# A change to a kernel

A Trainium2 kernel in raw Bass. Each change is traced through the code before it is run; then its result is given, and at the end why.

## The inputs

From the reference program:

~~~python
kernel_name = 'mk_xattn_ffn_d1_seqx_r4_17b2b6'
~~~

The reference program's inputs, by name, type and shape:

~~~text
x: float32 [1, 2048, 256]
ctx_1024: float32 [1, 1601, 256]
L0_xattn_w1: float32 [256, 1024]
L0_xattn_b1: float32 [1024]
L0_xattn_w2: float32 [1024, 256]
L0_xattn_b2: float32 [256]
L0_xattn_g1: float32 [256]
L0_xattn_beta1: float32 [256]
L0_xattn_g2: float32 [256]
L0_xattn_beta2: float32 [256]
L0_xattn_g3: float32 [256]
L0_xattn_beta3: float32 [256]
L0_ffn_wg: float32 [8, 256]
L0_ffn_w1: float32 [8, 512, 256]
L0_ffn_w3: float32 [8, 512, 256]
L0_ffn_w2: float32 [8, 256, 512]
~~~

## The kernel

This version passes the check below. Parts that the changes do not touch are left out, as marked.

~~~python
import numpy as np
import concourse.bass as bass
from concourse import mybir
from contextlib import ExitStack
F32, F16, U32, I32 = mybir.dt.float32, mybir.dt.float16, mybir.dt.uint32, mybir.dt.int32
ALU = mybir.AluOpType
ACT = mybir.ActivationFunctionType
X = mybir.AxisListType.X
P = 128
S, D = 2048, 256
L = 1601
DFF = 1024
NE, NI = 8, 512
TOP = 2
NT = S // P
KD = D // P
NZ = -(-L // P)
ZR = L - (NZ - 1) * P
KF = DFF // P
KI = NI // P
CH = 4 * P
TB = 4
NB = NT // TB
def full_tiles(blocks):
    return -(-(blocks * TB * TOP * P - NE * (P - 1)) // P)
PHASES = ((NB - 2, 0, full_tiles(NB - 2)),
          (NB - 1, full_tiles(NB - 2), full_tiles(NB - 1)),
          (NB, full_tiles(NB - 1), (TOP * S + NE * (P - 1)) // P))
EPS = 1e-5
WS = 64.0
SM = float(D) ** -0.5
MASKED = -60000.0
NP = KD * 2 + KI * D // CH
NJ = (TOP * S + NE * (P - 1)) // P
BL = NT
LISTS = (NE - 1) * BL + NJ
PW = 832
PARTS = ((0, 0), (0, 1), (1, 0))
def xattn_ffn_moe(nc, x, z, zT, w1, w2, wgT, we, b1, rows, out):
    with ExitStack() as ctx:
        def sb(name, shape, dt=F32):
            return ctx.enter_context(nc.sbuf_tensor(name, shape, dt))
        def sem(name):
            return ctx.enter_context(nc.semaphore(name))
        hrow = nc.dram_tensor("hrow", (S + P, 2 * D), F16, kind="Internal").ap()
        lists = nc.dram_tensor("lists", (LISTS * P, 2), U32, kind="Internal").ap()
        ident = sb("ident", [P, P])
# ... lines 48 to 67 left out
        NA = NE * NP * 2 * CH
# ... lines 69 to 87 left out
        ybT = ph[:, 0:2048].rearrange("p (a k c) -> p a k c", a=2, k=KD)
# ... lines 89 to 129 left out
        def inside(buf, at, shape, dt=F32):
            n = int(np.prod(shape[1:]))
            v = buf[:].rearrange("p a b -> p (a b)")[:, at:at + n].bitcast(dt)
            names = " ".join("abc"[:len(shape) - 1])
            return v.rearrange(f"p ({names}) -> p {names}", **{k: d for k, d in zip("abc", shape[1:])})
# ... lines 135 to 148 left out
        ps = [ctx.enter_context(nc.psum_tensor(f"ps{n}", [P, CH], F32)) for n in range(8)]
        psT = ps[4:6]
# ... lines 151 to 163 left out
        sm = {n: sem(n) for n in names}
        def wide(n, a=None):
            return (lambda q: stage[:, q, :n]) if a is None else \
                   (lambda q: stage[:, q, :n].rearrange("p (a n) -> p a n", a=a))
        pieces = []
# ... lines 169 to 172 left out
                       zs[:ZR, 1, NZ - 1, :], 1.0))
        for k in range(KD):
            for a, b in ((0, L // 2), (L // 2, L)):
                pieces.append((zT[k * P:(k + 1) * P, a:b], wide(b - a), zTs[:, 0, k, a:b], zTs[:, 1, k, a:b], 1.0))
        for k in range(KD):
            for a in range(0, DFF, CH):
                pieces.append((w1[k * P:(k + 1) * P, a:a + CH], wide(CH), w1s[:, 0, k, a:a + CH],
                               w1s[:, 1, k, a:a + CH], WS))
        for k in range(0, KF, 2):
            pieces.append((w2[k * P:(k + 2) * P, :].rearrange("(a p) d -> p a d", p=P), wide(2 * D, 2),
                           w2s[:, 0, k:k + 2, :], w2s[:, 1, k:k + 2, :], WS))
        pieces.append((wgT.rearrange("(k p) e -> p k e", p=P), wide(KD * NE, KD), wgs[:, 0], wgs[:, 1], WS))
        def expert_piece(n):
            return (we[n, :, :] if isinstance(n, int) else we[bass.ds(n, 1), :, :].rearrange("a p c -> p (a c)"),
                    wide(CH), ew[:, n, 0, :], ew[:, n, 1, :], WS)
        N_SELF = 2 * NT - 6
        first = 2 * NP
        for n in range(first, first + N_SELF - len(pieces)):
            pieces.append(expert_piece(n))
        second = n + 1
        assert first >= FREE0
        LAST = 2 * NP - 1
        assert second - 1 + NT - 1 < FREE1
        rest = list(range(second + NT - 1, NE * NP))
        def wait(eng, name, n):
            eng.wait_ge(sm[name], n)
        def split_load(sp, piece, g, q):
            sp.wait_ge(sm["st_lo"], g - 1) if not (isinstance(g, int) and g < 2) else None
            sp.dma_start(piece[1](q), piece[0]).then_inc(sm[f"stage_in{q}"], 16)
        def split_hi(act_, piece, g, q):
            act_.wait_ge(sm[f"stage_in{q}"], 8 * (g - q) + 16)
            nc.scalar.activation(piece[2], piece[1](q), ACT.Copy, scale=piece[4]).then_inc(sm["st_hi"], 1)
        def split_lo(dve, piece, g, q):
            dve.wait_ge(sm["st_hi"], g + 1)
            nc.vector.scalar_tensor_tensor(piece[3], piece[1](q), piece[4], piece[2], ALU.mult,
                                           ALU.subtract).then_inc(sm["st_lo"], 1)
        def split_cross(fn, eng, s):
            if isinstance(s, int) and s > LAST:
                g = N_SELF + LAST + s
                fn(eng, expert_piece(s + (second - 1)), g, g % 2)
                return
            if isinstance(s, int) and s == 0:
                fn(eng, expert_piece(0), N_SELF, 0)
                return
            fn(eng, expert_piece(s), 2 * s + (N_SELF - 1), 1)
            fn(eng, expert_piece(s + (second - 1)), 2 * s + N_SELF, 0)
        G_FF = N_SELF + LAST + NT
        per = -(-len(rest) // NB)
        def split_ff(fn, eng, j, some=None):
            for m, n in enumerate(rest[j * per:(j + 1) * per]):
                g = G_FF + j * per + m
                if some is None or m in some:
                    fn(eng, expert_piece(n), g, g % 2)
        def bridge_dve():
            nc.vector.memset(bridge[:, 0:1], 0.0)
        def bridge_pool(col):
            nc.gpsimd.tensor_tensor(bridge[:, col:col + 1], expo[:, 0:1], expo[:, 0:1], ALU.mult)
        def chunk_of(i):
            return -(-(i + 1) // 4)
        EARLY = 4
        S_CH = [0]
        for i in range(NT):
            S_CH.append(S_CH[-1] + chunk_of(i))
        C_CH = -(-L // CH)
        CW = [CH] * (C_CH - 1) + [L - CH * (C_CH - 1)]
        L0_STATS = {0: 2, 2: 3}
        L0_NORM = {1: 2, 3: 3}
        L0_TRANS = {0: 1, 2: 2, 4: 3}
        L0_VLO = {1: 1, 3: 2, 5: 3}
        SPLITS = [0, 0, 1, 1] + [2] * (NT - 4)
        RANKS2_AT, H_AT, LOGITS_AT, RANKS_AT = 2, 4, 6, 8
        E_LOOP = RANKS_AT + 2
        LOOP = (2, NT - 4)
        block = ctx.enter_context(nc.Block())
        def store_x1(sp, j):
            wait(sp, "n_x1", j + 1)
            sp.dma_start(out[j * TB * P:(j + 1) * TB * P, :].rearrange("(m p) d -> p m d", p=P),
                         y[:, j * TB:(j + 1) * TB, :]).then_inc(sm["x1_out"], 16)
        def store_h(sp, j):
            wait(sp, "m_hlo", j + 1)
            sp.dma_start(hrow[j * TB * P:(j + 1) * TB * P, :].rearrange("(m p) c -> p m c", p=P),
                         hs.rearrange("p m a d -> p m (a d)")).then_inc(sm["h_out"], 16)
        @block.sync
        def _(sp):
            def load_x(b, name):
                sp.dma_start(xin[:, b % 2], x[b * TB * P:(b + 1) * TB * P, :].rearrange("(m p) d -> p m d", p=P)
                             ).then_inc(sm[name + str(b % 2)], 16)
            for b in range(NB):
                sp.dma_start(y[:, b * TB:(b + 1) * TB, :],
# ... lines 262 to 286 left out
            def load_rec(n, q):
                at = sp.value_load(tab[0:1, 1, bass.ds(n, 1)], min_val=0, max_val=LISTS - 1)
                sp.dma_start(rec[:, n, :], lists[bass.ds(at * P, P), :]).then_inc(sm[f"rec_in{q}"], 16)
# ... lines 290 to 319 left out
        def _(pool):
# ... lines 321 to 334 left out
            def l0_rstd(b):
                wait(pool, "l0_var", b + 1)
                g.tensor_tensor(rstd4[:], veps4[:], expo[:], ALU.pow).then_inc(sm["l0_rstd"], 1)
            def l0_vlo(b):
                wait(pool, "l0_vhi", b + 1)
                g.tensor_tensor(yv[:, 1, b * TB:(b + 1) * TB, :], y[:, b * TB:(b + 1) * TB, :],
                                yv[:, 0, b * TB:(b + 1) * TB, :], ALU.subtract).then_inc(sm["l0_vlo"], 1)
            l0_rstd(0)
            l0_rstd(1)
# ... lines 344 to 359 left out
            def ln_rstd(pre, i, q):
                pool.wait_ge(sm[pre + "var"], i + 1)
                g.tensor_tensor(rstd[:, q, :], veps[:, q, :], expo[:, 0:1], ALU.pow).then_inc(sm[pre + "rstd"], 1)
            def ln_affine(pre, i, q, row):
                pool.wait_ge(sm[pre + "nrm"], i + 1)
                g.tensor_tensor(nrm[:, q, :], nrm[:, q, :], vec[:, row, :], ALU.mult).then_inc(sm[pre + "gam"], 1)
                pool.wait_ge(sm[pre + "gam"], i + 1)
                if not isinstance(i, int):
                    bridge_pool(1)
                g.tensor_tensor(y[:, i, :], nrm[:, q, :], vec[:, row + 1, :], ALU.add).then_inc(sm[pre + "y"], 1)
            def q_stage(t, q):
                if not (isinstance(t, int) and t < 2):
                    pool.wait_ge(sm["c_qtr"], t - 1)
                    if not isinstance(t, int):
                        bridge_pool(2)
                g.tensor_copy(qst[:, q, :], y[:, t, :]).then_inc(sm["c_qst"], 1)
# ... lines 376 to 391 left out
            def c_step(i, q):
                if not isinstance(i, int) or i + 3 < NT:
                    q_stage(i + 3, 1 - q)
                ln_rstd("c_", i, q)
                ln_affine("c_", i, q, 2)
# ... lines 397 to 404 left out
            def bc(row, n=TB):
                return vec[:, row, :].unsqueeze(1).broadcast_to([P, n, D])
            def blk(j):
                return y[:, j * TB:(j + 1) * TB, :]
            def x_beta(j):
                wait(pool, f"x2_in{j % 2}", 16 * (j // 2 + 1))
                g.tensor_tensor(xin[:, j % 2], xin[:, j % 2], bc(1), ALU.add).then_inc(sm["f_xb"], 1)
            def y_b2(j):
                wait(pool, "f_ytr", j + 1)
                g.tensor_tensor(blk(j), blk(j), bc(4), ALU.add).then_inc(sm["n_yb"], 1)
            def rstd_of(pre, j):
                wait(pool, pre + "var", j + 1)
                g.tensor_tensor(rstd4[:], veps4[:], expo[:], ALU.pow).then_inc(sm[pre + "rstd"], 1)
            def scatter(j, ms):
                wait(pool, "r_slot", j + 1)
                wait(pool, "r_rec", TOP * (j + 1))
                for m in ms:
                    for c in range(TOP):
                        t = j * TB + m
                        g.indirect_dma_start(lists, bass.IndirectOffsetOnAxis(slots[:, c, t:t + 1], 0),
                                             recs[:, t, c, :], None).then_inc(sm["rec_out"], 16)
# ... lines 426 to 442 left out
            def phase_of(n):
                return [p for p, (_, n0, n1) in enumerate(PHASES) if n0 <= n < n1][0]
            def rows_of(p):
                return PHASES[p][0] * TB * P if p < 2 else S + P
            def gather(n):
                if n >= 2:
                    wait(pool, "e_xtr", n - 1)
                p = phase_of(n)
                wait(pool, "h_out", 16 * PHASES[p][0])
                wait(pool, f"rec_in{n % 4}", 16 * (n // 4 + 1))
                g.indirect_dma_start(xg[:, n % 2, :], None, hrow[:rows_of(p), :],
                                     bass.IndirectOffsetOnAxis(rec[:, n, 0:1], 0)).then_inc(sm[f"e_x{n % 2}"], 16)
            def add(n):
                p = phase_of(n)
                wait(pool, "x1_out", 16 * PHASES[p][0])
                wait(pool, "e_y", n + 1)
                if n:
                    wait(pool, "e_add", 16 * n)
                g.indirect_dma_start(out[:rows_of(p), :], bass.IndirectOffsetOnAxis(rec[:, n, 0:1], 0),
                                     ys[:, n % 2, :], None, compute_op=ALU.add).then_inc(sm["e_add"], 16)
            def recs_loaded(p):
                for q in range(4):
                    wait(pool, f"rec_in{q}", 16 * ((PHASES[p][2] - q + 3) // 4))
# ... lines 466 to 482 left out
        def _(act_):
            a = nc.scalar
            def copy(o, i):
                return a.activation(o, i, ACT.Copy)
            def l0_his(b):
                for k in range(KD):
                    wait(act_, "l0_tr", KD * b + k + 1)
                    copy(yT[:, 0, k, b * TB:(b + 1) * TB, :],
                         ps[2 + k][:].rearrange("p (m t) -> p m t", m=TB)).then_inc(sm["l0_hi"], 1)
                copy(yv[:, 0, b * TB:(b + 1) * TB, :], y[:, b * TB:(b + 1) * TB, :]).then_inc(sm["l0_vhi"], 1)
            def exps(pre, q, count, c, w):
                act_.wait_ge(sm[pre + "bias"], count)
                a.activation(prob[:, q, c * CH:c * CH + w], ps[c][:, :w], ACT.Exp, bias=nbias[:, q, :], scale=SM,
                             accum_out=esum[:, q, c:c + 1]).then_inc(sm[pre + "exp"], 1)
            def q_hi(t, q, k):
                act_.wait_ge(sm["c_qtr"], t + 1)
                copy(qT[:, q, 0, :, :], psT[k][:, P:P + D].rearrange("p (k t) -> p k t", k=KD)).then_inc(sm["c_qhi"], 1)
            def c_exps(t, q, c):
                exps("c_", q, t + 1, c, CW[c])
            grp = [0]
            def s_his(i, g):
                n = min(4, i + 1 - 4 * g)
                grp[0] += 1
                wait(act_, "s_tr", grp[0])
                copy(probT[:, i % 2, 0, 4 * g:4 * g + n, :],
                     psT[(grp[0] - 1) % 2][:, :n * P].rearrange("p (k t) -> p k t", k=n)).then_inc(sm["s_hi"], 1)
            def s_exps(i, c):
                exps("s_", i % 2, i + 1, c, min(CH, (i + 1) * P - c * CH))
# ... lines 511 to 534 left out
            def c_his(i, q, g, nxt2=False):
                act_.wait_ge(sm["c_tr"], 4 * i + g + 1)
                if nxt2:
                    act_.wait_ge(sm["c_qtr"], i + 3)
                n = 4 if g < 3 else 1
                r = P if g < 3 else ZR
                copy(probT[:r, q, 0, 4 * g:4 * g + n, :],
                     psT[g % 2][:r, :n * P].rearrange("p (k t) -> p k t", k=n)).then_inc(sm["c_hi"], 1)
            def c_step(i, q, nxt=True, nxt2=True):
                c_his(i, q, 0)
                c_his(i, q, 1)
                c_his(i, q, 2)
                if nxt:
                    for c in range(C_CH):
                        c_exps(i + 1, 1 - q, c)
                c_his(i, q, 3, nxt2)
                if nxt2:
                    q_hi(i + 2, q, 1)
                split_cross(split_hi, act_, i)
            for i in range(LOOP[0]):
                c_step(i, i % 2)
            with act_.Fori(LOOP[0], LOOP[1] - 1, 2) as i:
                c_step(i, 0)
                c_step(i + 1, 1)
            for i in range(LOOP[1], NT - 1):
                c_step(i, i % 2, i + 1 < NT, i + 2 < NT)
            def y_hi(j):
                wait(act_, "f_ytr", j + 1)
                for k in range(KD):
                    copy(ybT[:, 0, k, :], psT[k][:]).then_inc(sm["f_yhi"], 1)
            def relu(j, f):
                n = j * KF + f
                wait(act_, "f_up", n + 1)
                a.activation(hidT[:, 0, f, :], ps[f % 2][:], ACT.Relu, bias=b1c[:, f:f + 1], scale=1.0 / WS)
                if n >= 4:
                    wait(act_, "f_lo", n - 3)
                a.activation(hid[:, f % 4, :], ps[f % 2][:], ACT.Relu, bias=b1c[:, f:f + 1],
                             scale=1.0 / WS).then_inc(sm["f_hi"], 1)
            def h_hi(j):
                wait(act_, "m_h", TB * (j + 1))
                if j:
                    wait(act_, "h_out", 16 * j)
                copy(hs[:, :, 0, :], h4).then_inc(sm["m_hhi"], 1)
            def h_copy(j):
                wait(act_, "h_tr", j + 1)
                for n in range(2):
                    copy(hT[:, 2 * n:2 * n + 2].rearrange("p m a k c -> p (m a k c)"),
                         ps[2 + n][:].bitcast(F16)).then_inc(sm["h_cp"], 1)
            def gates(j):
                wait(act_, "r_dl", j + 1)
                a.activation(ex[:], dl[:], ACT.Exp).then_inc(sm["r_exp"], 1)
            wait(act_, "b1_in", 16)
            y_hi(0)
            i = NT - 1
            c_his(i, i % 2, 0)
            c_his(i, i % 2, 1)
            relu(0, 0)
            relu(0, 1)
            c_his(i, i % 2, 2)
            c_his(i, i % 2, 3)
            relu(0, 2)
            relu(0, 3)
            split_cross(split_hi, act_, i)
            for j in range(NB):
                for f in range(0 if j else EARLY, KF):
                    relu(j, f)
                    if j > 1 and f == 1:
                        gates(j - 2)
                if j + 1 < NB:
                    y_hi(j + 1)
                split_ff(split_hi, act_, j, (0, 1))
                if j:
                    h_hi(j - 1)
                split_ff(split_hi, act_, j, (2, 3))
                if j:
                    h_copy(j - 1)
            def x_copy(n, q):
                act_.wait_ge(sm["e_xtr"], n + 1)
                copy(xT[:, q, :, :].rearrange("p b c -> p (b c)"), psO[q][:, D:].bitcast(F16)).then_inc(sm["e_xcp"], 1)
            def silu(n, q):
                act_.wait_ge(sm["e_up"], n + 1)
                a.activation(sil[:, q, :], ps[2 * q][:], ACT.Silu, scale=1.0 / WS).then_inc(sm["e_sil"], 1)
            def act_hi(n, q):
                act_.wait_ge(sm["e_tr"], n + 1)
                copy(actT[:, q, 0, :, :].rearrange("p k t -> p (k t)"), psT[q][:]).then_inc(sm["e_ahi"], 1)
            def e_step(n, q, nxt=True):
                silu(n, q)
                act_hi(n - 1, 1 - q)
                if nxt:
                    x_copy(n + 1, 1 - q)
# ... lines 625 to 644 left out
        def _(pe):
            t = nc.tensor
            def mm3(o, lhs, rhs, first, last):
                for n, (a, b) in enumerate(PARTS):
                    r = t.matmul(o, lhs(a), rhs(b), start=first and n == 0, stop=last and n == 2)
                return r
            def l0_trans(b):
                if b:
                    wait(pe, "l0_lo", KD * b)
                for m in range(TB):
                    wait(pe, "l0_nrm", TB * b + m + 1)
                    for k in range(KD):
                        r = t.transpose(ps[2 + k][:, m * P:(m + 1) * P], y[:, b * TB + m, k * P:(k + 1) * P], ident[:])
                        if m == TB - 1:
                            r.then_inc(sm["l0_tr"], 1)
            wait(pe, "consts", 9)
            l0_trans(0)
            def q_trans(i, q, k):
                pe.wait_ge(sm["c_qst"], i + 1)
                for m in range(KD):
                    r = t.transpose(psT[k][:, (m + 1) * P:(m + 2) * P], qst[:, q, m * P:(m + 1) * P], ident[:])
                r.then_inc(sm["c_qtr"], 1)
            def c_scores(i, q, cs, first=False):
                if 0 in cs:
                    pe.wait_ge(sm["c_qlo"], i + 1)
                for c in cs:
                    if not first:
                        pe.wait_ge(sm["c_exp"], 4 * i + (c - 3))
                    w = CW[c]
                    for k in range(KD):
                        r = mm3(ps[c][:, :w], lambda a: qT[:, q, a, k, :],
                                lambda b: zTs[:, b, k, c * CH:c * CH + w], k == 0, k == KD - 1)
                    r.then_inc(sm["c_scores"], 1)
# ... lines 678 to 709 left out
            def s_pv(i, g):
                wait(pe, "s_lo", S_CH[i] + g + 1)
                if g == 0:
                    wait(pe, "l0_vlo", i // TB + 1)
                    if i >= 2:
                        wait(pe, "s_u", i - 1)
                for m in range(4 * g, min(4 * g + 4, i + 1)):
                    r = mm3(psO[i % 2][:, :D], lambda a: probT[:, i % 2, a, m, :], lambda b: yv[:, b, m, :],
                            m == 0, m == i)
                if 4 * g + 4 >= i + 1:
                    r.then_inc(sm["s_pv"], 1)
            s_scores(0, (0,))
            for i in range(NT):
# ... lines 723 to 737 left out
                for g in range(ng):
                    s_pv(i, g)
                    if g == 0 and ng > 3:
                        s_trans(i, 3)
                if i in L0_TRANS:
                    l0_trans(L0_TRANS[i])
                if i == NT - 2:
                    wait(pe, "s_lo", grp[0])
                    q_trans(0, 0, 0)
                    q_trans(1, 1, 1)
            def c_trans(i, q, g):
                if g >= 2 or not (isinstance(i, int) and i == 0):
                    pe.wait_ge(sm["c_lo"], 4 * i + g - 1)
                else:
                    pe.wait_ge(sm["s_lo"], S_CH[NT])
                if isinstance(i, int) and i == NT - 1 and g == 0:
                    pe.wait_ge(sm["f_ylo"], KD)
                if g == 1 and not (isinstance(i, int) and i == 0):
                    pe.wait_ge(sm["c_qlo"], min(i + 2, NT) if isinstance(i, int) else i + 2)
                if g == 0:
                    pe.wait_ge(sm["c_exp"], 4 * i + 4)
                for m in range(4 * g, min(4 * g + 4, NZ)):
                    r_ = P if m < NZ - 1 else ZR
                    r = t.transpose(psT[g % 2][:r_, (m % 4) * P:(m % 4 + 1) * P],
                                    prob[:, q, m * P:m * P + r_], ident[:])
                r.then_inc(sm["c_tr"], 1)
            def c_pv(i, q, g):
                pe.wait_ge(sm["c_lo"], 4 * i + g + 1)
                if g == 0:
                    if isinstance(i, int) and i < 2:
                        pe.wait_ge(sm["s_u"], NT - 1 + i)
                    else:
                        pe.wait_ge(sm["c_u"], i - 1)
                for m in range(4 * g, min(4 * g + 4, NZ)):
                    r_ = P if m < NZ - 1 else ZR
                    r = mm3(psO[q][:, :D], lambda a: probT[:r_, q, a, m, :], lambda b: zs[:r_, b, m, :],
                            m == 0, m == NZ - 1)
                if g == 3:
                    r.then_inc(sm["c_pv"], 1)
            def c_step(i, q, nxt=True, nxt2=True):
                c_trans(i, q, 0)
                c_trans(i, q, 1)
                if nxt:
                    c_scores(i + 1, 1 - q, (0, 1))
                c_trans(i, q, 2)
                if nxt:
                    c_scores(i + 1, 1 - q, (2, 3))
                c_pv(i, q, 0)
                c_trans(i, q, 3)
                if nxt2:
                    q_trans(i + 2, q, 1)
                c_pv(i, q, 1)
                c_pv(i, q, 2)
                c_pv(i, q, 3)
            for i in range(LOOP[0]):
                c_step(i, i % 2)
            with pe.Fori(LOOP[0], LOOP[1] - 1, 2) as i:
                c_step(i, 0)
                c_step(i + 1, 1)
            for i in range(LOOP[1], NT - 1):
                c_step(i, i % 2, i + 1 < NT, i + 2 < NT)
            def y_trans(j):
                wait(pe, "c_y", TB * (j + 1))
                wait(pe, "c_lo", 4 * (NT if j else NT - 1))
                if j:
                    wait(pe, "f_ylo", KD * j)
                for k in range(KD):
                    for m in range(TB):
                        r = t.transpose(psT[k][:, m * P:(m + 1) * P], y[:, j * TB + m, k * P:(k + 1) * P], ident[:])
                r.then_inc(sm["f_ytr"], 1)
            def ups(j, fs):
                wait(pe, "f_ylo", KD * (j + 1))
                for f in fs:
                    if j > 1 and f == 2:
                        ranks(j - 2)
                        if j == NB - 1:
                            counts(0)
                    if KF * j + f >= 2:
                        wait(pe, "f_hi", KF * j + f - 1)
                    for k in range(KD):
                        r = mm3(ps[f % 2][:], lambda a: w1s[:, a, k, f * P:(f + 1) * P], lambda b: ybT[:, b, k, :],
                                k == 0, k == KD - 1)
                    r.then_inc(sm["f_up"], 1)
            def down(j, m):
                n = j * TB + m
                if n >= 2:
                    wait(pe, "n_u", n - 1)
                for f in range(KF):
                    if m == 0:
                        wait(pe, "f_lo", KF * j + f + 1)
                    r = mm3(psO[m % 2][:, :D], lambda a: hidT[:, a, f, m * P:(m + 1) * P], lambda b: w2s[:, b, f, :],
                            f == 0, f == KF - 1)
                r.then_inc(sm["f_down"], 1)
            def h_trans(j):
                wait(pe, "m_hlo", j + 1)
                if j:
                    wait(pe, "r_rk", j)
                    wait(pe, "r_used", max(0, j - (NB - 3))) if j > NB - 3 else None
                for m in range(TB):
                    for a in range(2):
                        for k in range(KD):
                            c = ((m % 2) * 2 * KD + a * KD + k) * P
                            r = t.transpose(ps[2 + m // 2][:].bitcast(F16)[:, c:c + P],
                                            hs[:, m, a, k * P:(k + 1) * P], ident16[:])
                r.then_inc(sm["h_tr"], 1)
            def logits(j):
                wait(pe, "h_cp", 2 * (j + 1))
                for m in range(TB):
                    for k in range(KD):
                        r = mm3(ps[2][:, m * NE:(m + 1) * NE], lambda a: hT[:, m, a, k, :], lambda b: wgs[:, b, k, :],
                                k == 0, k == KD - 1)
                r.then_inc(sm["r_logit"], 1)
            def ranks(j):
                wait(pe, "consts", 19)
                wait(pe, "r_cho", j + 1)
                for m in range(TB):
                    n = j * TB + m
                    o = ps[3][:, m * NE:(m + 1) * NE]
                    r = t.matmul(o, tri[:], cho[:, n, :], start=True, stop=n == 0)
                    for b in range(n):
                        r = t.matmul(o, ones[:], cho[:, b, :], start=False, stop=b == n - 1)
                r.then_inc(sm["r_rank"], 1)
            def counts(p):
                tiles = PHASES[p][0] * TB
                for n in range(tiles):
                    r = t.matmul(ps[2][:, CH - NE:], ones[:], cho[:, n, :], start=n == 0, stop=n == tiles - 1)
                r.then_inc(sm["r_count"], 1)
            y_trans(0)
            i = NT - 1
            c_trans(i, i % 2, 0)
            c_trans(i, i % 2, 1)
            wait(pe, "st_lo", N_SELF)
            ups(0, (0, 1))
            c_trans(i, i % 2, 2)
            c_pv(i, i % 2, 0)
            c_trans(i, i % 2, 3)
            ups(0, (2, 3))
            for g in (1, 2, 3):
                c_pv(i, i % 2, g)
            for j in range(NB):
                ups(j, range(0 if j else EARLY, KF))
                if not j:
                    wait(pe, "c_u", NT)
                if j + 1 < NB:
                    y_trans(j + 1)
                down(j, 0)
                down(j, 1)
                down(j, 2)
                if j:
                    h_trans(j - 1)
                down(j, 3)
                if j:
                    logits(j - 1)
            def x_trans(n, q):
                pe.wait_ge(sm[f"e_x{q}"], 8 * (n - q) + 16)
                if not (isinstance(n, int) and n < 4):
                    pe.wait_ge(sm["e_y"], n - 3)
                for b in range(2 * KD):
                    r = t.transpose(psO[q][:, D:].bitcast(F16)[:, b * P:(b + 1) * P], xg[:, q, b * P:(b + 1) * P],
                                    ident16[:])
                r.then_inc(sm["e_xtr"], 1)
            def e_ups(n, q):
                at = pe.value_load(tab[0:1, 0, bass.ds(n, 1)], min_val=0, max_val=(NE - 1) * NP)
                pe.wait_ge(sm["e_xcp"], n + 1)
                if not (isinstance(n, int) and n < 2):
                    pe.wait_ge(sm["e_act"], n - 1)
                for h in range(2):
                    for k in range(KD):
                        r = mm3(ps[2 * q + h][:], lambda a: xT[:, q, a * KD + k, :],
                                lambda b: ew[:, at + (k * 2 + h), b, :], k == 0, k == KD - 1)
                r.then_inc(sm["e_up"], 1)
            def e_trans(n, q):
                pe.wait_ge(sm["e_act"], n + 1)
                if not (isinstance(n, int) and n < 2):
                    pe.wait_ge(sm["e_alo"], n - 1)
                for k in range(KI):
                    r = t.transpose(psT[q][:, k * P:(k + 1) * P], act[:, q, k * P:(k + 1) * P], ident[:])
                r.then_inc(sm["e_tr"], 1)
            def e_downs(n, q, nxt=2):
                at = pe.value_load(tab[0:1, 0, bass.ds(n, 1)], min_val=0, max_val=(NE - 1) * NP)
                pe.wait_ge(sm["e_alo"], n + 1)
                if nxt:
                    pe.wait_ge(sm["e_xcp"], n + 1 + nxt)
                for k in range(KI):
                    r = mm3(psO[q][:, :D], lambda a: actT[:, q, a, k, :],
                            lambda b: ew[:, at + (2 * KD + k // 2), b, (k % 2) * D:(k % 2 + 1) * D],
                            k == 0, k == KI - 1)
                r.then_inc(sm["e_down"], 1)
# ... lines 926 to 936 left out
            x_trans(2, 0)
            def e_step(n, q, nxt=True, between=None, banks=None):
                if banks:
                    banks()
                e_ups(n, q)
                e_trans(n - 1, 1 - q)
                if between:
                    between()
                if nxt:
                    x_trans(n + 1, 1 - q)
                e_downs(n - 2, q)
            def routed(j):
                ranks(j)
                counts(j - (NB - 3))
            def routing_read(j):
                wait(pe, "r_rk", j + 1)
                wait(pe, "r_used", j - (NB - 3) + 1)
# ... lines 954 to 967 left out
        def _(dve):
            v = nc.vector
            links = [0]
            def link(ins):
                links[0] += 1
                ins.then_inc(sm["chain"], 1)
                dve.wait_ge(sm["chain"], links[0])
            def normalise(pre, src, q, i):
                dve.wait_ge(sm[pre + "rstd"], i + 1)
                v.tensor_scalar(nrm[:, q, :], src, mv[:, q, 0:1], rstd[:, q, :], ALU.subtract,
                                ALU.mult).then_inc(sm[pre + "nrm"], 1)
            def aggregate4(pre, b):
                for m in range(TB):
                    v.bn_aggr(mv4[:, m, :], stat4[:, m, :]).then_inc(sm[pre + "agg"], 1)
                wait(dve, pre + "agg", TB * (b + 1))
                v.tensor_scalar(veps4[:], mv4[:, :, 1], EPS, None, ALU.add).then_inc(sm[pre + "var"], 1)
            def normalise4(pre, src, dst, b, done):
                wait(dve, pre + "rstd", b + 1)
                for m in range(TB):
                    v.tensor_scalar(dst(m), src(m), mv4[:, m, 0:1], rstd4[:, m:m + 1], ALU.subtract,
                                    ALU.mult).then_inc(sm[done], 1)
            def l0_stats(b, parts=(0, 1)):
                if 0 in parts:
                    wait(dve, f"x_in{b}", 16)
                    for m in range(TB):
                        v.bn_stats(stat4[:, m, :], y[:, b * TB + m, :]).then_inc(sm["l0_stat"], 1)
                if 1 in parts:
                    wait(dve, "l0_stat", TB * (b + 1))
                    if b:
                        wait(dve, "l0_nrm", TB * b)
                    aggregate4("l0_", b)
            def l0_norm(b):
                tile = lambda m: y[:, b * TB + m, :]
                normalise4("l0_", tile, tile, b, "l0_nrm")
            def l0_los(b):
                for k in range(KD):
                    wait(dve, "l0_hi", KD * b + k + 1)
                    v.tensor_tensor(yT[:, 1, k, b * TB:(b + 1) * TB, :],
                                    ps[2 + k][:].rearrange("p (m t) -> p m t", m=TB),
                                    yT[:, 0, k, b * TB:(b + 1) * TB, :], ALU.subtract).then_inc(sm["l0_lo"], 1)
            l0_stats(0)
            l0_stats(1, (0,))
# ... lines 1010 to 1012 left out
            def maxes(pre, q, c, w, scores):
                dve.wait_ge(sm[pre + "scores"], scores)
                v.tensor_reduce(cmax[:, q, c:c + 1], ps[c][:, :w], X, ALU.max).then_inc(sm[pre + "cmax"], 1)
            def bias(pre, q, n, i, count):
                dve.wait_ge(sm[pre + "cmax"], count)
                v.tensor_reduce(nmax[:, q, :], cmax[:, q, :n], X, ALU.max, negate=True).then_inc(sm[pre + "nmax"], 1)
                dve.wait_ge(sm[pre + "nmax"], i + 1)
                v.tensor_scalar(nbias[:, q, :], nmax[:, q, :], SM, None, ALU.mult).then_inc(sm[pre + "bias"], 1)
            def sums(pre, q, n, i, count):
                dve.wait_ge(sm[pre + "exp"], count)
                v.tensor_reduce(rsum[:, q, :], esum[:, q, :n], X, ALU.add).then_inc(sm[pre + "rsum"], 1)
                dve.wait_ge(sm[pre + "rsum"], i + 1)
                v.reciprocal(rinv[:, q, :], rsum[:, q, :]).then_inc(sm[pre + "rinv"], 1)
            def residual(pre, i, q):
                dve.wait_ge(sm[pre + "rinv"], i + 1)
                dve.wait_ge(sm[pre + "pv"], i + 1)
                v.scalar_tensor_tensor(u[:, q, :], psO[q][:, :D], rinv[:, q, :], y[:, i, :], ALU.mult,
                                       ALU.add).then_inc(sm[pre + "u"], 1)
            def row_stats(pre, i, q):
                dve.wait_ge(sm[pre + "u"], i + 1)
                v.bn_stats(stat[:, q, :], u[:, q, :]).then_inc(sm[pre + "stat"], 1)
            def row_aggr(pre, i, q):
                dve.wait_ge(sm[pre + "stat"], i + 1)
                if not isinstance(i, int):
                    bridge_dve()
                v.bn_aggr(mv[:, q, :], stat[:, q, :]).then_inc(sm[pre + "agg"], 1)
            def row_var(pre, i, q):
                dve.wait_ge(sm[pre + "agg"], i + 1)
                v.tensor_scalar(veps[:, q, :], mv[:, q, 1:2], EPS, None, ALU.add).then_inc(sm[pre + "var"], 1)
            ROWS = (residual, row_stats, row_aggr, row_var)
            def between(ones_, others):
                for n in range(max(len(ones_), len(others))):
                    for part in (ones_, others):
                        if n < len(part):
                            part[n]()
            def q_lo(t, q, k):
                dve.wait_ge(sm["c_qhi"], t + 1)
                v.tensor_tensor(qT[:, q, 1, :, :], psT[k][:, P:P + D].rearrange("p (k t) -> p k t", k=KD),
                                qT[:, q, 0, :, :], ALU.subtract).then_inc(sm["c_qlo"], 1)
            def c_max(i, q, c):
                maxes("c_", q, c, CW[c], 4 * i + c + 1)
            def c_bias(i, q):
                bias("c_", q, C_CH, i, 4 * i + 4)
            grp = [0]
            def s_los(i, g):
                n = min(4, i + 1 - 4 * g)
                grp[0] += 1
                wait(dve, "s_hi", grp[0])
                k = (grp[0] - 1) % 2
                v.tensor_tensor(probT[:, i % 2, 1, 4 * g:4 * g + n, :],
                                psT[k][:, :n * P].rearrange("p (k t) -> p k t", k=n),
                                probT[:, i % 2, 0, 4 * g:4 * g + n, :], ALU.subtract).then_inc(sm["s_lo"], 1)
            def s_max(i, c):
                maxes("s_", i % 2, c, min(CH, (i + 1) * P - c * CH), S_CH[i] + c + 1)
            def s_bias(i):
                bias("s_", i % 2, chunk_of(i), i, S_CH[i + 1])
            def s_norm(i):
                if i >= 2:
                    wait(dve, "s_y", i - 1)
                normalise("s_", u[:, i % 2, :], i % 2, i)
# ... lines 1073 to 1078 left out
            v.tensor_scalar(fill[:, :, 0], fill[:, :, 0], P - 1, S, ALU.bitwise_and,
                            ALU.bitwise_or).then_inc(sm["fill_made"], 1)
            def later(f, *args):
                return lambda: f(*args)
            for i in range(NT):
# ... lines 1084 to 1110 left out
                if i == NT - 2:
                    q_lo(0, 0, 0)
                    q_lo(1, 1, 1)
            def c_los(i, q, g, nxt2=False):
                n = 4 if g < 3 else 1
                r = P if g < 3 else ZR
                dve.wait_ge(sm["c_hi"], 4 * i + g + 1)
                if nxt2:
                    dve.wait_ge(sm["c_qhi"], i + 3)
                v.tensor_tensor(probT[:r, q, 1, 4 * g:4 * g + n, :],
                                psT[g % 2][:r, :n * P].rearrange("p (k t) -> p k t", k=n),
                                probT[:r, q, 0, 4 * g:4 * g + n, :], ALU.subtract).then_inc(sm["c_lo"], 1)
            def c_norm(i, q):
                if isinstance(i, int) and i < 2:
                    wait(dve, "s_y", NT - 1 + i)
                else:
                    dve.wait_ge(sm["c_y"], i - 1)
                normalise("c_", u[:, q, :], q, i)
            def c_step(i, q, nxt=True, nxt2=True):
                c_los(i, q, 0)
                c_los(i, q, 1)
                before = ("s_", NT - 1) if isinstance(i, int) and i == 0 else ("c_", i - 1)
                maxs = [later(c_max, i + 1, 1 - q, c) for c in range(C_CH)] if nxt else []
                maxs.insert(2, later(c_los, i, q, 2))
                if nxt:
                    maxs.append(later(c_bias, i + 1, 1 - q))
                between(maxs, [later(f, *before, 1 - q) for f in ROWS])
                sums("c_", q, C_CH, i, 4 * i + 4)
                if isinstance(i, int) and i == 0:
                    s_norm(NT - 1)
                else:
                    c_norm(i - 1, 1 - q)
                c_los(i, q, 3, nxt2)
                if nxt2:
                    q_lo(i + 2, q, 1)
                split_cross(split_lo, dve, i)
            for i in range(LOOP[0] + 2):
                c_step(i, i % 2)
            with dve.Fori(LOOP[0] + 2, LOOP[1] - 1, 2) as i:
                c_step(i, 0)
                c_step(i + 1, 1)
            for i in range(LOOP[1], NT - 1):
                c_step(i, i % 2, i + 1 < NT, i + 2 < NT)
            def y_lo(j):
                for k in range(KD):
                    wait(dve, "f_yhi", KD * j + k + 1)
                    v.tensor_tensor(ybT[:, 1, k, :], psT[k][:], ybT[:, 0, k, :], ALU.subtract).then_inc(sm["f_ylo"], 1)
            def hid_lo(j, f):
                wait(dve, "f_hi", KF * j + f + 1)
                v.tensor_tensor(hidT[:, 1, f, :], hid[:, f % 4, :], hidT[:, 0, f, :],
                                ALU.subtract).then_inc(sm["f_lo"], 1)
            def out_tile(j, m):
                n = j * TB + m
                wait(dve, "f_down", n + 1)
                wait(dve, "n_yb", j + 1)
                v.scalar_tensor_tensor(u4[:, m, :], psO[m % 2][:, :D], 1.0 / WS, y[:, n, :], ALU.mult,
                                       ALU.add).then_inc(sm["n_u"], 1)
                wait(dve, "n_u", n + 1)
                v.bn_stats(stat4[:, m, :], u4[:, m, :]).then_inc(sm["n_stat"], 1)
            def out_moments(j):
                wait(dve, "n_stat", TB * (j + 1))
                aggregate4("n_", j)
            def centre(j):
                for m in range(TB):
                    r = v.scalar_tensor_tensor(u4[:, m, :], u4[:, m, :], mv4[:, m, 0:1], vec[:, 0, :],
                                               ALU.subtract, ALU.mult)
                r.then_inc(sm["n_cen"], 1)
            def first_out(j):
                wait(dve, "n_rstd", j + 1)
                wait(dve, "n_cen", j + 1)
                wait(dve, "f_xb", j + 1)
                for m in range(TB):
                    r = v.scalar_tensor_tensor(y[:, j * TB + m, :], u4[:, m, :], rstd4[:, m:m + 1],
                                               xin[:, j % 2, m, :], ALU.mult, ALU.add)
                r.then_inc(sm["n_x1"], 1)
            def x1_stats(j):
                wait(dve, "n_x1", j + 1)
                for m in range(TB):
                    v.bn_stats(stat4[:, m, :], y[:, j * TB + m, :]).then_inc(sm["m_stat"], 1)
            def x1_aggr(j):
                wait(dve, "m_stat", TB * (j + 1))
                aggregate4("m_", j)
            def h_norm(j):
                normalise4("m_", lambda m: y[:, j * TB + m, :], lambda m: h4[:, m, :], j, "m_h")
            def h_lo(j):
                wait(dve, "m_hhi", j + 1)
                v.tensor_tensor(hs[:, :, 1, :], h4, hs[:, :, 0, :], ALU.subtract).then_inc(sm["m_hlo"], 1)
            recf = recs[:].bitcast(F32)
            def choose(j):
# ... lines 1200 to 1208 left out
                link(r)
                v.tensor_tensor(dl[:], top[:, :, 1], top[:, :, 0], ALU.subtract).then_inc(sm["r_dl"], 1)
                link(v.tensor_copy(topf[:], topi[:, :, 0:TOP]))
                for c in range(TOP):
# ... lines 1213 to 1216 left out
            def weigh(j):
                b = slice(j * TB, (j + 1) * TB)
                wait(dve, "r_exp", j + 1)
                link(v.tensor_scalar(den[:], ex[:], 1.0, WS, ALU.add, ALU.mult))
                v.reciprocal(recf[:, b, 0, 1], den[:]).then_inc(sm["r_rec"], 1)
                wait(dve, "r_rec", TOP * j + 1)
                v.tensor_tensor(recf[:, b, 1, 1], ex[:], recf[:, b, 0, 1], ALU.mult).then_inc(sm["r_rec"], 1)
            def place(j):
                wait(dve, "r_rank", j + 1)
                v.tensor_tensor(slot, ps[3][:, :TB * NE].rearrange("p (m e) -> p m e", m=TB),
                                ebase[:].unsqueeze(1).broadcast_to([P, TB, NE]), ALU.add).then_inc(sm["r_rk"], 1)
                wait(dve, "r_rk", j + 1)
                for c in range(TOP):
                    link(v.tensor_tensor(prod, slot, oh[:, c], ALU.mult))
                    link(v.tensor_reduce(slotf[:, c, :], prod, X, ALU.add))
                v.tensor_copy(slots[:, :, j * TB:(j + 1) * TB], slotf[:]).then_inc(sm["r_slot"], 1)
            def table_counts(p):
                wait(dve, "r_count", p + 1)
                cut = cuts if p == 2 else cutf
                v.tensor_tensor(used, ps[2][:, CH - NE:].unsqueeze(2).broadcast_to([P, NE, NT]),
                                cut[:].unsqueeze(1).broadcast_to([P, NE, NT]), ALU.is_gt).then_inc(sm["r_used"], 1)
                wait(dve, "r_used", p + 1)
            def table(p):
# ... lines 1240 to 1252 left out
                if p:
                    link(v.tensor_tensor(more[:, :n], taken[:, 1:], taken[:, :n], ALU.subtract))
                    link(v.tensor_tensor(skip[:, :n], skip[:, :n], more[:, :n], ALU.add))
                link(v.tensor_tensor(ju, pa, skip[:, :n].unsqueeze(1).broadcast_to([P, nj, n]), ALU.mult))
                v.tensor_reduce(tabf[:, 1, at], ju, X, ALU.add)
                link(v.tensor_reduce(tabf[:, 0, at], pa, X, ALU.add))
                link(v.tensor_scalar(tab[:, 0, at], tabf[:, 0, at], float(NP), None, ALU.mult))
                if p:
                    v.scalar_tensor_tensor(tab[:, 1, at], tabf[:, 1, at], taken[:, 0:1], jot[:, :nj], ALU.add,
                                           ALU.add).then_inc(sm["r_tab"], 1)
                else:
                    v.tensor_tensor(tab[:, 1, at], tabf[:, 1, at], jot[:, :nj], ALU.add).then_inc(sm["r_tab"], 1)
                if p < 2:
                    wait(dve, "r_tab", p + 1)
                    link(v.tensor_tensor(more[:], rem[:], icum[:], ALU.subtract))
                    link(v.tensor_scalar(more[:], more[:], float(nj), 0.0, ALU.add, ALU.max))
                    if p:
                        link(v.tensor_tensor(more[:], more[:], rem[:], ALU.min))
                        link(v.tensor_tensor(taken[:], taken[:], more[:], ALU.add))
                    else:
                        link(v.tensor_tensor(taken[:], more[:], rem[:], ALU.min))
            y_lo(0)
            i, q = NT - 1, (NT - 1) % 2
            c_los(i, q, 0)
            c_los(i, q, 1)
            for f in ROWS:
                f("c_", i - 1, 1 - q)
            hid_lo(0, 0)
            hid_lo(0, 1)
            c_los(i, q, 2)
            sums("c_", q, C_CH, i, 4 * i + 4)
            c_norm(i - 1, 1 - q)
            c_los(i, q, 3)
            hid_lo(0, 2)
            hid_lo(0, 3)
            split_cross(split_lo, dve, i)
            for f in ROWS:
                f("c_", i, q)
            c_norm(i, q)
            for j in range(NB):
                for f in range(0 if j else EARLY, KF):
                    hid_lo(j, f)
                    if j:
                        if f == 0:
                            centre(j - 1)
                        if f == 1:
                            first_out(j - 1)
                        if f == 2 and j > 1:
                            weigh(j - 2)
                            place(j - 2)
                            if j == NB - 1:
                                table_counts(0)
# ... lines 1305 to 1308 left out
                if j + 1 < NB:
                    y_lo(j + 1)
                else:
                    table(0)
# ... lines 1313 to 1327 left out
            def gated(n, q):
                dve.wait_ge(sm["e_sil"], n + 1)
                v.scalar_tensor_tensor(act[:, q, :], ps[2 * q + 1][:], 1.0 / WS, sil[:, q, :], ALU.mult,
                                       ALU.mult).then_inc(sm["e_act"], 1)
            def act_lo(n, q):
                dve.wait_ge(sm["e_ahi"], n + 1)
                v.tensor_tensor(actT[:, q, 1, :, :].rearrange("p k t -> p (k t)"), psT[q][:],
                                actT[:, q, 0, :, :].rearrange("p k t -> p (k t)"), ALU.subtract).then_inc(sm["e_alo"], 1)
            def weighted(n, q):
                dve.wait_ge(sm["e_down"], n + 1)
                if not (isinstance(n, int) and n < 2):
                    dve.wait_ge(sm["e_add"], 16 * n - 16)
                v.tensor_scalar(ys[:, q, :], psO[q][:, :D], rec.bitcast(F32)[:, n, 1:2], None,
                                ALU.mult).then_inc(sm["e_y"], 1)
            def e_step(n, q):
                gated(n, q)
                act_lo(n - 1, 1 - q)
                weighted(n - 2, q)
# ... lines 1346 to 1378 left out
def kernel(**inputs):
# ... lines 1380 to 1400 left out
    args = [nc.dram_tensor(k, v.shape, mybir.dt.from_np(v.dtype), kind="ExternalInput").ap()
            for k, v in arrays.items()]
    out = nc.dram_tensor("out", (S + P, D), F32, kind="ExternalOutput").ap()
# ... lines 1404 to 1407 left out
~~~

## The check

Each version is built for the chip and then run in the instruction-level simulator with its race detector on. The run must end, and the outputs must be finite and agree with the reference within bounds. A version can fail by a data race, a semaphore race, a deadlock, NaN or inf, wrong values, a read of memory that it has not written, or a refusal by the build. The simulator fills memory that was never written with NaN and refuses most reads of bytes that still belong to an earlier tile.

## Change 1, to the kernel above

~~~diff
--- before.py
+++ after.py
@@ -185,7 +185,7 @@
         def expert_piece(n):
             return (we[n, :, :] if isinstance(n, int) else we[bass.ds(n, 1), :, :].rearrange("a p c -> p (a c)"),
                     wide(CH), ew[:, n, 0, :], ew[:, n, 1, :], WS)
-        N_SELF = 2 * NT - 6
+        N_SELF = 2 * NT - 4
         first = 2 * NP
         for n in range(first, first + N_SELF - len(pieces)):
             pieces.append(expert_piece(n))
@@ -239,10 +239,12 @@
         L0_NORM = {1: 2, 3: 3}
         L0_TRANS = {0: 1, 2: 2, 4: 3}
         L0_VLO = {1: 1, 3: 2, 5: 3}
-        SPLITS = [0, 0, 1, 1] + [2] * (NT - 4)
+        SPLITS = [0, 0] + [2] * (NT - 2)
         RANKS2_AT, H_AT, LOGITS_AT, RANKS_AT = 2, 4, 6, 8
         E_LOOP = RANKS_AT + 2
         LOOP = (2, NT - 4)
+        def psY(j):
+            return psT if j else ps[2:4]
         block = ctx.enter_context(nc.Block())
         def store_x1(sp, j):
             wait(sp, "n_x1", j + 1)
@@ -561,7 +563,7 @@
             def y_hi(j):
                 wait(act_, "f_ytr", j + 1)
                 for k in range(KD):
-                    copy(ybT[:, 0, k, :], psT[k][:]).then_inc(sm["f_yhi"], 1)
+                    copy(ybT[:, 0, k, :], psY(j)[k][:]).then_inc(sm["f_yhi"], 1)
             def relu(j, f):
                 n = j * KF + f
                 wait(act_, "f_up", n + 1)
@@ -584,17 +586,15 @@
                 wait(act_, "r_dl", j + 1)
                 a.activation(ex[:], dl[:], ACT.Exp).then_inc(sm["r_exp"], 1)
             wait(act_, "b1_in", 16)
-            y_hi(0)
             i = NT - 1
             c_his(i, i % 2, 0)
             c_his(i, i % 2, 1)
-            relu(0, 0)
-            relu(0, 1)
+            y_hi(0)
             c_his(i, i % 2, 2)
             c_his(i, i % 2, 3)
-            relu(0, 2)
-            relu(0, 3)
             split_cross(split_hi, act_, i)
+            for f in range(EARLY):
+                relu(0, f)
             for j in range(NB):
                 for f in range(0 if j else EARLY, KF):
                     relu(j, f)
@@ -750,8 +750,6 @@
                     pe.wait_ge(sm["c_lo"], 4 * i + g - 1)
                 else:
                     pe.wait_ge(sm["s_lo"], S_CH[NT])
-                if isinstance(i, int) and i == NT - 1 and g == 0:
-                    pe.wait_ge(sm["f_ylo"], KD)
                 if g == 1 and not (isinstance(i, int) and i == 0):
                     pe.wait_ge(sm["c_qlo"], min(i + 2, NT) if isinstance(i, int) else i + 2)
                 if g == 0:
@@ -798,12 +796,14 @@
                 c_step(i, i % 2, i + 1 < NT, i + 2 < NT)
             def y_trans(j):
                 wait(pe, "c_y", TB * (j + 1))
-                wait(pe, "c_lo", 4 * (NT if j else NT - 1))
                 if j:
+                    wait(pe, "c_lo", 4 * NT)
                     wait(pe, "f_ylo", KD * j)
+                else:
+                    wait(pe, "c_exp", 4 * NT)
                 for k in range(KD):
                     for m in range(TB):
-                        r = t.transpose(psT[k][:, m * P:(m + 1) * P], y[:, j * TB + m, k * P:(k + 1) * P], ident[:])
+                        r = t.transpose(psY(j)[k][:, m * P:(m + 1) * P], y[:, j * TB + m, k * P:(k + 1) * P], ident[:])
                 r.then_inc(sm["f_ytr"], 1)
             def ups(j, fs):
                 wait(pe, "f_ylo", KD * (j + 1))
@@ -862,18 +862,19 @@
                 for n in range(tiles):
                     r = t.matmul(ps[2][:, CH - NE:], ones[:], cho[:, n, :], start=n == 0, stop=n == tiles - 1)
                 r.then_inc(sm["r_count"], 1)
-            y_trans(0)
             i = NT - 1
             c_trans(i, i % 2, 0)
             c_trans(i, i % 2, 1)
+            y_trans(0)
+            c_pv(i, i % 2, 0)
+            c_trans(i, i % 2, 2)
+            c_pv(i, i % 2, 1)
+            c_trans(i, i % 2, 3)
             wait(pe, "st_lo", N_SELF)
             ups(0, (0, 1))
-            c_trans(i, i % 2, 2)
-            c_pv(i, i % 2, 0)
-            c_trans(i, i % 2, 3)
+            c_pv(i, i % 2, 2)
+            c_pv(i, i % 2, 3)
             ups(0, (2, 3))
-            for g in (1, 2, 3):
-                c_pv(i, i % 2, g)
             for j in range(NB):
                 ups(j, range(0 if j else EARLY, KF))
                 if not j:
@@ -1154,7 +1155,7 @@
             def y_lo(j):
                 for k in range(KD):
                     wait(dve, "f_yhi", KD * j + k + 1)
-                    v.tensor_tensor(ybT[:, 1, k, :], psT[k][:], ybT[:, 0, k, :], ALU.subtract).then_inc(sm["f_ylo"], 1)
+                    v.tensor_tensor(ybT[:, 1, k, :], psY(j)[k][:], ybT[:, 0, k, :], ALU.subtract).then_inc(sm["f_ylo"], 1)
             def hid_lo(j, f):
                 wait(dve, "f_hi", KF * j + f + 1)
                 v.tensor_tensor(hidT[:, 1, f, :], hid[:, f % 4, :], hidT[:, 0, f, :],
@@ -1271,21 +1272,16 @@
                         link(v.tensor_tensor(taken[:], taken[:], more[:], ALU.add))
                     else:
                         link(v.tensor_tensor(taken[:], more[:], rem[:], ALU.min))
-            y_lo(0)
             i, q = NT - 1, (NT - 1) % 2
             c_los(i, q, 0)
             c_los(i, q, 1)
-            for f in ROWS:
-                f("c_", i - 1, 1 - q)
-            hid_lo(0, 0)
-            hid_lo(0, 1)
-            c_los(i, q, 2)
+            y_lo(0)
+            between([later(c_los, i, q, g) for g in (2, 3)], [later(f, "c_", i - 1, 1 - q) for f in ROWS])
             sums("c_", q, C_CH, i, 4 * i + 4)
             c_norm(i - 1, 1 - q)
-            c_los(i, q, 3)
-            hid_lo(0, 2)
-            hid_lo(0, 3)
             split_cross(split_lo, dve, i)
+            for f in range(EARLY):
+                hid_lo(0, f)
             for f in ROWS:
                 f("c_", i, q)
             c_norm(i, q)
~~~

### Trace

1. Hunks in order.
 - `N_SELF` goes from 26 to 28, which shifts `second`, `G_FF`, `rest` and every stage index `g`.
 - `SPLITS` becomes two zeros and fourteen twos. `psY(j)` is new: `ps[2:4]` for block 0, else `psT` (`ps[4:6]`).
 - ACT: `y_hi` reads `psY(j)`. At the tail, `y_hi(0)` moves after `c_his` 1, and `relu(0, 0..3)` after `split_cross`.
 - PE: `c_trans` loses the `f_ylo` wait. `y_trans(0)` drops its `c_lo` 60 wait, takes `c_exp` 64, and writes banks 2 and 3. The tail order changes.
 - DVE: `y_lo` reads `psY(j)`. The tail interleaves `c_los` 2 and 3 with `ROWS` of tile 14, and `hid_lo` 0..3 come later.

2. Split counts. Old `SPLITS` sum to 2 + 24 = 26; new to 28, equal to `N_SELF`. With NP = 4 + 2 = 6, LAST is 11. In `split_cross`, s = 0 gives g = 28 in slot 0. s = 1 gives 29 in slot 1 and 30 in slot 0. s = 11 gives 49 and 50, and s = 12 gives 28 + 11 + 12 = 51. s = 15 gives 54, and `G_FF` = 28 + 11 + 16 = 55. The sequence is contiguous. Parity also holds, since 28 is even, so `8 * (g - q) + 16` still names the right load of each `stage_in`.

3. Which expert pieces go where? `second` grows by 2, because two more expert pieces are filled before it. Cross steps write `s + second - 1` for s = 1..15, and `rest` begins at `second + 15`, so no piece is skipped or doubled. `rest` shrinks by 2 while `G_FF` grows by 2, so the total number of stage pieces is unchanged. `per` is recomputed from `len(rest)`, and the `some` tuples (0,1) and (2,3) cover up to four pieces; a smaller `per` only leaves some empty.

4. `assert second - 1 + NT - 1 < FREE1`: the left side grows by 2. FREE1 and some of the piece list are in omitted lines, so the margin cannot be computed here. `FREE0` compares with `first` = 12, unchanged. The self loop that consumes `SPLITS` is also left out.

5. Does the earlier splitting break a stage slot? `split_load` waits `st_lo >= g - 1`, so piece g - 2 of the same slot has been consumed. `split_hi` waits for the DMA's full count and `split_lo` for `st_hi` g + 1. That protocol does not depend on which step holds the piece.

6. Removed `f_ylo` wait in `c_trans(15, 0)`. It protected psT from `y_lo(0)` readers, which now read banks 2 and 3. What remains for psT[0]? Its last user is `c_trans(14, 2)`, read finally by `c_los(14, 2)`, which brings `c_lo` to 59. The wait for i = 15, g = 0 is 60 + 0 - 1 = 59. For psT[1], g = 1 waits `c_lo` 60 (tile 14, group 3) and `c_qlo` min(17, 16) = 16, which covers the q columns. Groups 2 and 3 wait 61 and 62, the low readers of groups 0 and 1. Covered.

7. Are banks 2 and 3 free at `y_trans(0)`? Their last writers are `c_scores(15, ...)` for c = 2, 3, earlier on PE; the Trainium skill states that matmuls complete in program order. Readers are `c_max` on DVE and `exps` on ACT. Each exp waits `c_bias`, which follows all four maxima through `c_cmax` and `c_nmax`. Each tile adds four, so `c_exp` 64 is all sixteen tiles. Both readers are finished before the first transpose.

8. Within the new banks: `f_ytr` fires on the last of eight transposes, PE being in order. `y_hi(0)` waits 1, and `y_lo` for k waits `f_yhi` k + 1. While DVE reads bank 2, ACT may read bank 3. The Trainium skill makes collisions a matter of the same bank and quadrant, so these do not collide. Next PE use of bank 2 is `h_trans(0)`, far behind `ups(0)`, which waits `f_ylo` 2. `ups` itself uses banks 0 and 1, whose tile-15 exps are also under `c_exp` 64.

9. `y_trans(1)` goes back to psT, waiting `c_lo` 64 and `f_ylo` 2. The last psT readers are `c_los(15, 2)` and `c_los(15, 3)`, counts 63 and 64. Closed by `wait(pe, "c_lo", 4 * NT)`.

10. Could the new tail deadlock? Walk it.
 - PE: trans 0, trans 1 and `y_trans(0)` need only tile-14 results and `c_y` 4. ACT runs `c_his` 0 and 1, then `y_hi(0)`. DVE runs `c_los` 0 and 1 (`c_lo` 62), then `y_lo` (`f_ylo` 2).
 - PE `c_pv` 0 needs `c_lo` 61 and `c_u` 14; residual 13 ran in DVE step 14. Trans 2 needs 61, pv 1 needs 62, trans 3 needs 62. All come from work already issued.
 - ACT `c_his` 2 and 3 follow `c_tr` 63 and 64. DVE does `c_los` 2, residual 14 (needs `c_pv` 15, already done), `c_los` 3.
 - PE `ups(0, (0, 1))` needs `st_lo` 28 and `f_ylo` 2. pv 2 and 3 need `c_lo` 63 and 64, neither depending on the ups.

11. `ups(0, (2, 3))` waits `f_hi` 1 and 2, from relu 0 and 1 after ACT's `split_hi` of s = 15. That needs load g = 54, whose `st_lo` 53 comes from the split of s = 14, already issued. No loop back to the ups.

12. Then `ups` 4..7 need relus. `relu(0, 4)` needs `f_lo` 1 and `relu(0, 7)` needs `f_lo` 4. DVE issues `hid_lo` 0..3 before `ROWS` of tile 15, whose residual needs `c_pv` 16, already ahead on PE. `hid` has four slots, so relu 0..3 need no wait. PE's `c_u` 16 follows from that residual, and guards psO for `down`. `c_norm(14)` needs `c_rstd` 15, from variance 14 before it on DVE; Pool's tail lines are left out, but `f_ytr` 1 does not depend on tile-14 normalisation.

13. Row buffers: residual 14 uses `rinv[:, 0]` while `sums` writes slot 1; `c_norm(14)` precedes `ROWS` of 15, which use slot 1. `row_stats`, `row_aggr` and `row_var` still each wait their predecessor's semaphore despite the interleaving.

14. ybT and hidT overlays: `y_hi(0)` and the relus now run later than in the passing order relative to tile 15's reads, so any aliased reader has had more time and more PE work is ordered before `f_ytr`. `y_b2(0)` still waits `f_ytr` before altering block 0 of `y`.

15. Forecast: no fault follows from the printed lines. The riskiest new access is `y_trans(0)` writing the score banks, closed by `wait(pe, "c_exp", 4 * NT)`. The residual doubt is the unseen FREE1 margin and the self-loop placement of two splits at steps 2 and 3. A pass is expected.

Verdict before the run: it passes the check (chance of passing: 83 in 100).

### Result

The version passed the check.

## Why change 1 passed

A near version deadlocked:

~~~text
DeadlockException: Deadlock detected!
simulate(): machine quiescent with 54 timeline(s) still parked — deadlock:
  core 0 I-109: parked on SemWait { wait: SyncWait { sync_type: semaphore, id: 111, ant_name: Some("st_lo"), wait_mode: sem_ge_imm, wait_value: Some(23), wait_reg: None }, receive_overhead_ns: 0 }
  core 0 I-1793: parked on SemWait { wait: SyncWait { sync_type: semaphore, id: 108, ant_name: Some("stage_in0"), wait_mode: sem_ge_imm, wait_value: Some(208), wait_reg: None }, receive_overhead_ns: 8 }
[cut]
~~~

From that version to this one:

~~~diff
--- before.py
+++ after.py
@@ -240,5 +240,5 @@
         L0_TRANS = {0: 1, 2: 2, 4: 3}
         L0_VLO = {1: 1, 3: 2, 5: 3}
-        SPLITS = [0, 0, 1, 1] + [2] * (NT - 6) + [3, 3]
+        SPLITS = [0, 0] + [2] * (NT - 2)
         RANKS2_AT, H_AT, LOGITS_AT, RANKS_AT = 2, 4, 6, 8
         E_LOOP = RANKS_AT + 2
~~~

The easiest place to break was the stage ring, not the new banks. It has two slots: `split_load` holds load g behind `sp.wait_ge(sm["st_lo"], g - 1)`, so load g needs the `split_lo` of piece g - 2. In the self loop `SPLITS = [0, 0] + [2] * (NT - 2)` gives no step more than two pieces, so each step's loads depend only on pieces split in earlier steps.

The near version had the same total, 28, but ended in `[3, 3]`. Its first 14 entries sum to 22, so step 14 takes pieces 22, 23 and 24. The message fits: `st_lo` at 23 is the load of piece 24 waiting for piece 22's low half, and `stage_in0` at 208 is `split_hi` of g = 24, since 8 * 24 + 16 = 208. ACT waits for that load inside the step that must also release piece 22. Likely DVE stood at an earlier wait on ACT in that step; the self loop is left out, so the rest of the cycle is inferred.

The bank move is held by `wait(pe, "c_exp", 4 * NT)` in `y_trans(0)`: 64 exps mean that all score maxima and exps on banks 2 and 3 have finished. The two-slot rule comes from the code, the deadlock from the message.

On a chip. No chip run of this version is shown, and a pass in the simulator leaves that open.

The trace in hindsight. The forecast was right; steps 6 to 9 close the bank move. The stage ring was closed wrongly.
Step 1, "every stage index `g`", is too wide: only the indices built from `N_SELF` or `G_FF` shift, and the list pieces 0 to 25 keep their places.
Step 5, "does not depend on which step holds the piece", holds for the data in a slot but is false for progress: three pieces in step 14 deadlocked at the same total of 28.
Step 10, "need only tile-14 results and `c_y` 4", is false: `c_trans(15, 0)` also waits `c_exp` 64, tile 15's exps, issued in step 14.
Step 11, "comes from the split of s = 14", is false: 53 comes from g = 52, s = 13; s = 14 is g = 53 and brings 54.
Step 14 argues from "more time" and left-out overlay definitions, so it is a guess. The pass settles the step 4 doubts, the `FREE1` assert and the loop placement, for the simulator.

To carry over. When pieces are redistributed over the steps of a loop that feeds a two-slot ring, check the largest count in one step against the slots, not only the total: a third piece needs the first one's consumer to finish within that same step.
